# A change to a kernel

A Trainium2 kernel in Tile for eight cores. Each change is traced through the code before it is run; then its result is given, and at the end why.

## The inputs

From the reference program:

~~~python
kernel_name = 'mk_adaln_d1_jaxref_r8_1e1e9a'
~~~

The reference program's inputs, by name, type and shape, before any split over the cores:

~~~text
L0_attn_x: bfloat16 [8, 256, 128]
L0_attn_wq: bfloat16 [128, 128]
L0_attn_bq: bfloat16 [128]
L0_attn_wk: bfloat16 [128, 128]
L0_attn_bk: bfloat16 [128]
L0_attn_wv: bfloat16 [128, 128]
L0_attn_bv: bfloat16 [128]
L0_attn_wo: bfloat16 [128, 128]
L0_attn_bo: bfloat16 [128]
L0_ffn_Wqkv: bfloat16 [6, 128, 3072]
L0_ffn_q_scale: bfloat16 [6, 64]
L0_ffn_k_scale: bfloat16 [6, 64]
L0_ffn_Wo: bfloat16 [6, 1024, 128]
L0_ffn_ln_g: bfloat16 [6, 128]
L0_ffn_ln_b: bfloat16 [6, 128]
L0_ffn_W1: bfloat16 [6, 128, 682]
L0_ffn_b1: bfloat16 [6, 682]
L0_ffn_W2: bfloat16 [6, 341, 128]
L0_ffn_b2: bfloat16 [6, 128]
L0_c: bfloat16 [8, 128]
L0_wmod: bfloat16 [128, 768]
~~~

## The kernel

This version passes the check below.

~~~python
import math
import ml_dtypes
import numpy as np
from concourse import bass, mybir
DT = mybir.dt
AF = mybir.ActivationFunctionType
OP = mybir.AluOpType
BF = DT.bfloat16
F32 = DT.float32
DEPTH = 6
NEG = -1.0e30
def input_shard_spec():
    return {
        "L0_attn_x": (("core_a", "core_b", "hbm"), None, None),
        "L0_c": (("core_a", "core_b", "hbm"), None),
    }
def _bf(a):
    return np.asarray(a, np.float32).astype(ml_dtypes.bfloat16)
def _rotary():
    half = np.arange(0, 64, 2, dtype=np.float32)
    inv_freq = 1.0 / 10000.0 ** (half / 64)
    t = np.arange(256, dtype=np.float32)
    fr = (t[:, None] * inv_freq[None, :]).astype(np.float64)
    base = (half + 0.4 * 64) / (1.4 * 64)
    power = (t - 128) / 16
    sc = base[None, :].astype(np.float64) ** power[:, None]
    c, s = np.cos(fr), np.sin(fr)
    tabs = [c * sc, s * sc, c / sc, s / sc]
    return np.stack([np.tile(x.T, (4, 1)) for x in tabs], 1)
def _consts():
    p = np.arange(128)
    ident = np.eye(128)
    j, i = p[:, None], p[None, :]
    mdiag = np.where((i - j >= 0) & (i - j <= 32), 0.0, NEG)
    i2 = 128 + np.arange(32)[None, :]
    mprev = np.where((i2 - j >= 0) & (i2 - j <= 32), 0.0, NEG)
    ones = np.ones((128, 128))
    cen = ident - 1.0 / 128
    avg = ones / 128
    selS = np.zeros((128, 2, 32))
    bcR = np.zeros((128, 8, 128))
    for qk in range(2):
        for hh in range(4):
            selS[32 * hh : 32 * hh + 32, qk, 4 * qk + hh] = 1
            for g in range(4):
                bcR[32 * g + 4 * qk + hh, qk * 4 + g, 32 * hh : 32 * hh + 32] = 1
    selD = np.zeros((128, 4, 32))
    selD[:, 0, 4:] = 1
    bcD = np.zeros((128, 8, 128))
    bc1 = np.zeros((128, 4, 128))
    for h in range(16):
        selD[:, h // 4, h // 4] = 1
        row = 32 * (h % 4) + h // 4
        bcD[row, h // 2, 64 * (h % 2) : 64 * (h % 2) + 64] = 1
        bc1[row, h // 4, 32 * (h % 4) : 32 * (h % 4) + 32] = 1
    f2 = lambda a: a.reshape(128, -1)
    parts = dict(ident=ident, ones=ones, cen=cen, avg=avg, selD=f2(selD), bc1=f2(bc1), tabs=f2(_rotary()),
                 mdiag=mdiag, mprev=mprev, selS=f2(selS), bcR=f2(bcR), bcD=f2(bcD))
    off, o, arrs = {}, 0, []
    for k, v in parts.items():
        off[k] = (o, v.shape[1])
        o += v.shape[1]
        arrs.append(v)
    cb = _bf(np.concatenate(arrs, 1))
    nA = off["tabs"][0]
    r = p % 32
    q_ma = ((r < 8) | ((r >= 16) & (r < 24))) * 1.0
    q_mb = ((r >= 8) & (r < 16)) * 1.0
    q_one = ((r >= 16) & (r < 24)) * 1.0
    k_ma = np.where(r < 8, -2.0, ((r >= 8) & (r < 16)) * 1.0)
    k_mb = ((r >= 16) & (r < 24)) * 1.0
    k_one = ((r >= 8) & (r < 16)) * 1.0
    cf = np.concatenate(
        [cen, avg, ident, np.stack([q_ma, q_mb, q_one, k_ma, k_mb, k_one, np.full(128, 1e-5), np.full(128, 10 * math.log(2.0))], 1)], 1
    ).astype(np.float32)
    return cb, off, cf, nA
HOP = {"SP": 0, "PE": 200, "ACT": 175, "DVE": 150, "POOL": 160}
SAME = {"SP": 0, "PE": 0, "ACT": 140, "DVE": 0, "POOL": 20}
SETS = {"E": "natural_log_exp_and_others", "G": "gelu_and_others", "Q": "sqrt_and_others", "L": "silu_and_others"}
LOAD = 1283
PEC = 0.7
class View:
    def __init__(self, h, chain, region):
        self.h, self.chain, self.region = h, chain, region
    def __getitem__(self, ix):
        return View(self.h, self.chain + [("get", ix)], self.region)
    def rearrange(self, s, **k):
        return View(self.h, self.chain + [("rearrange", s, k)], self.region)
    def unsqueeze(self, i):
        return View(self.h, self.chain + [("unsqueeze", i)], self.region)
    def to_broadcast(self, s):
        return View(self.h, self.chain + [("bc", s)], self.region)
    def ap(self):
        a = self.h.tile()
        for c in self.chain:
            if c[0] == "get":
                a = a[c[1]]
            elif c[0] == "rearrange":
                a = a.rearrange(c[1], **c[2])
            elif c[0] == "unsqueeze":
                a = a.unsqueeze(c[1])
            else:
                a = a.to_broadcast(c[1])
        return a
    def cols(self):
        n = 1
        for a, b in self.region[1:]:
            n *= b - a
        return n
class H:
    def __init__(self, mk, shape, dtype, psum=False, avail=0, prev=None):
        self.mk, self.shape, self.dtype, self.psum, self.avail, self.prev = mk, shape, dtype, psum, avail, prev
        self.t = None
        self.log = []
    def tile(self):
        if self.t is None:
            self.t = self.mk()
        return self.t
    def __getitem__(self, ix):
        if not isinstance(ix, tuple):
            ix = (ix,)
        reg = []
        for d, n in enumerate(self.shape):
            if d < len(ix):
                if isinstance(ix[d], slice):
                    a, b, st = ix[d].indices(n)
                    reg.append((a, b if st == 1 else a + ((b - a - 1) // st) * st + 1))
                else:
                    reg.append((ix[d], ix[d] + 1))
            else:
                reg.append((0, n))
        return View(self, [("get", ix)], reg)
def _hit(a, b):
    return all(x[0] < y[1] and y[0] < x[1] for x, y in zip(a, b))
class Rec:
    def __init__(self):
        self.ops = []
        self.grp = None
    def add(self, eng, cost, fn, reads, writes, st=None, lat=None, alt=None):
        if self.grp is not None:
            g = self.grp
            assert g["eng"] in (None, eng)
            g["eng"] = eng
            g["cost"] += cost
            g["fns"].append(fn)
            g["r"] += reads
            g["w"] += writes
            return
        self._push(eng, cost, [fn], reads, writes, st)
        self.ops[-1]["lat"] = lat
        self.ops[-1]["alt"] = alt
    def _push(self, eng, cost, fns, reads, writes, st):
        i = len(self.ops)
        deps, hs, ready, war = {}, {}, 0, set()
        for v, w in [(x, False) for x in reads] + [(x, True) for x in writes]:
            h = v.h
            ready = max(ready, h.avail)
            if w and h.prev is not None:
                for j, _, _ in h.prev.log:
                    deps[j] = True
                    war.add(j)
            for j, reg, jw in h.log:
                if j != i and (w or jw) and _hit(reg, v.region):
                    deps[j] = True
                    if w and not h.psum:
                        war.add(j)
            hs[id(h)] = h
        if eng != "PE":
            for v in reads:
                if v.h.psum:
                    for j, _, jw in v.h.log:
                        if jw:
                            self.ops[j]["deps"] = list(set(self.ops[j]["deps"]) | {k for k in war if k < j})
        for v in reads:
            v.h.log.append((i, v.region, False))
        for v in writes:
            v.h.log.append((i, v.region, True))
        self.ops.append(dict(eng=eng, cost=cost, fns=fns, deps=list(deps), st=st, ready=ready, hs=list(hs.values()), lat=None, alt=None))
    def group(self):
        rec = self
        class G:
            def __enter__(s):
                rec.grp = dict(eng=None, cost=0, fns=[], r=[], w=[])
            def __exit__(s, *a):
                g, rec.grp = rec.grp, None
                if a[0] is None:
                    rec._push(g["eng"], g["cost"], g["fns"], g["r"], g["w"], None)
        return G()
def _hop(o, p, e=None):
    if o["lat"] is not None:
        return o["lat"]
    e = e or o["eng"]
    return SAME[e] if p["eng"] == e and p["alt"] is None else HOP[e]
def _schedule(ops, prio, pen, spare):
    n = len(ops)
    succ = [[] for _ in range(n)]
    npred = [0] * n
    for i, o in enumerate(ops):
        for j in o["deps"]:
            succ[j].append(i)
            npred[i] += 1
    users = {}
    for i, o in enumerate(ops):
        for h in o["hs"]:
            if h.psum:
                users[id(h)] = users.get(id(h), 0) + 1
    live, banks = {}, [0] * 6
    free = dict(SP=0, PE=0, ACT=0, DVE=0, POOL=0)
    cur = None
    rdy = [o["ready"] for o in ops]
    cand = {e: set() for e in free}
    def offer(i):
        cand[ops[i]["eng"]].add(i)
        if ops[i]["alt"] is not None:
            cand[ops[i]["alt"][0]].add(i)
    for i in range(n):
        if npred[i] == 0:
            offer(i)
    order, makespan = [], 0
    while len(order) < n:
        best = None
        for e, c in cand.items():
            lst = []
            for i in c:
                o = ops[i]
                s = max(free[e], rdy[i])
                need = sum(1 for h in o["hs"] if h.psum and id(h) not in live)
                if need:
                    if len(banks) < need:
                        continue
                    s = max(s, banks[need - 1])
                    if len(banks) - need < spare and prio[i] < o["hi"]:
                        continue
                mis = e == "ACT" and o["st"] is not None and o["st"] != cur
                if mis:
                    s = max(s, free[e] + LOAD)
                lst.append((s, i, mis))
            if not lst:
                continue
            s0 = min(x[0] for x in lst)
            k = max((prio[i] - (pen if mis else 0), -i, s, i) for s, i, mis in lst if s <= s0 + 60)
            if best is None or k[2] < best[0]:
                best = (k[2], k[3], e)
        if best is None:
            print("DBG", len(order), n, len(banks), len(live), {e: [(i, sum(1 for h in ops[i]["hs"] if h.psum)) for i in list(c)[:6]] for e, c in cand.items()})
            if spare:
                return _schedule(ops, prio, pen, 0)
            return None
        s, i, e = best
        o = ops[i]
        alt = e != o["eng"]
        for c in cand.values():
            c.discard(i)
        if o["st"] is not None:
            cur = o["st"]
        f = s + (o["alt"][1] if alt else o["cost"])
        free[e] = f
        makespan = max(makespan, f)
        for h in o["hs"]:
            if h.psum:
                if id(h) not in live:
                    live[id(h)] = users[id(h)]
                    banks.pop(0)
                live[id(h)] -= 1
                if live[id(h)] == 0:
                    banks.append(f + HOP[e])
                    banks.sort()
        order.append((s, i, alt))
        for j in succ[i]:
            rdy[j] = max(rdy[j], f + _hop(o, ops[j], e))
            npred[j] -= 1
            if npred[j] == 0:
                offer(j)
    return makespan, order
def _best_order(ops):
    n = len(ops)
    tail = [0] * n
    succ = [[] for _ in range(n)]
    for i, o in enumerate(ops):
        for j in o["deps"]:
            succ[j].append(i)
    for i in range(n - 1, -1, -1):
        t = 0
        for j in succ[i]:
            t = max(t, tail[j] + _hop(ops[i], ops[j]))
        tail[i] = t + ops[i]["cost"]
        ops[i]["hi"] = 0
    top = max(tail)
    best = None
    rng = np.random.default_rng(1)
    for it in range(TRIES):
        amp = 0 if it < 4 else [300, 1000, 2500][it % 3]
        pen = [2000, 0, 4000, 8000][it % 4]
        prio = [t + amp * z for t, z in zip(tail, rng.standard_normal(n))]
        r = _schedule(ops, prio, pen, it // 2 % 2)
        if r is not None and (best is None or r[0] < best[0]):
            best = r
    assert best is not None
    return top, best
TRIES = 12
def kernel(tc, ins, outs):
    nc = tc.nc
    out = outs[0]
    consts = _consts()
    cb_d = nc.inline_tensor(consts[0], "cb_tab")
    cf_d = nc.inline_tensor(consts[2], "cf_tab")
    with tc.sbuf_pool(name="res", bufs=1) as R:
        mine = R.tile([128, 2, 128], BF, name="mine")
        every = R.tile([128, 2, 8, 128], BF, name="every")
        flag = R.tile([1, 1], DT.int32, name="flag")
        _compute(tc, ins, consts, cb_d, cf_d, mine, flag, False)
        with tc.collective(replica_groups=[list(range(8))], shared_outs=[every[:]], sems=2) as cc:
            for s in range(2):
                cc.remote_dma_broadcast_einops(every[:, s], mine[:, s], remote_sem=cc.sems[s], repeat="R p f -> S p R f")
            for s in range(2):
                cc.wait_inc(cc.sems[s], 16, acquire=[every[:, s]])
        for s in range(2):
            nc.sync.dma_start(out=out[:, 128 * s : 128 * s + 128, :].rearrange("r p d -> p r d"), in_=every[:, s])
def _compute(tc, ins, consts, cb_d, cf_d, mine_t, flag_t, safe):
    nc = tc.nc
    pe_, act_, dve_, pool_, sp = nc.tensor, nc.scalar, nc.vector, nc.gpsimd, nc.sync
    cb_np, off, cf_np, nA = consts
    rec = Rec()
    W = tc.sbuf_pool(name="w", bufs=1)
    PSP = tc.psum_pool(name="ps", bufs=1)
    NB = 6
    wp, pp_ = W.__enter__(), PSP.__enter__()
    def wt(shape, dtype, name, avail=0):
        h = H(None, shape, dtype, avail=avail)
        h.t = wp.tile(shape, dtype, name=name)
        return h
    slots = {}
    def st_(shape, dtype, tag, bufs=1):
        L = slots.setdefault(tag, [])
        prev = L[-bufs] if len(L) >= bufs else None
        h = H(lambda: wp.tile(shape, dtype, name=tag, tag=tag, bufs=bufs), shape, dtype, prev=prev)
        L.append(h)
        return h
    def sm(shape=(128, 512), dtype=F32):
        shape = list(shape)
        return H(lambda: pp_.tile(shape, dtype, name="sm", tag="sm", bufs=NB), shape, dtype, psum=True)
    def ap(x):
        return x.ap() if isinstance(x, View) else x
    def rd(*a):
        return [x for x in a if isinstance(x, View)]
    def slow(*a):
        return any(x.h.psum or x.h.dtype != BF for x in a if isinstance(x, View) and x.cols() > 4)
    def mm(o, l, r, n=None, **k):
        n = o.cols() if n is None else n
        c = max(30, n * PEC) * (4 if r.h.dtype == F32 else 1)
        rec.add("PE", c, lambda: pe_.matmul(ap(o), ap(l), ap(r), **k), [l, r] + ([] if k.get("start") else [o]), [o])
    def tr(o, i, idn):
        rec.add("PE", 70, lambda: pe_.transpose(ap(o), ap(i), ap(idn)), [i, idn], [o])
    cur = dict(st=None)
    def act(st, o, i, f, **k):
        ptr = sum(isinstance(k.get(x), View) for x in ("bias", "scale"))
        cost = (51 if i.h.psum else 93) + 0.833 * o.cols() + 93 * ptr
        def go():
            if st is not None and cur["st"] != st:
                act_.preload_act_table_set(SETS[st])
                cur["st"] = st
            act_.activation(ap(o), ap(i), f, **{a: ap(b) for a, b in k.items()})
        rec.add("ACT", cost, go, rd(i, *k.values()), [o], st)
    def ev(o, i, first="ACT"):
        a = ("ACT", 51 + 0.833 * o.cols(), lambda: act_.copy(ap(o), ap(i)))
        d = ("DVE", 65 + 1.04 * o.cols(), lambda: dve_.tensor_copy(ap(o), ap(i)))
        if first == "DVE":
            a, d = d, a
        rec.add(*a, [i], [o], alt=d)
    def tt(o, a, b, op, eng="DVE"):
        c = 65 + o.cols() * (1.04 if slow(o, a, b) else 0.52) if eng == "DVE" else 25 + 2 * o.cols()
        e = dve_ if eng == "DVE" else pool_
        rec.add(eng, c, lambda: e.tensor_tensor(ap(o), ap(a), ap(b), op), [a, b], [o])
    def ts(o, a, s1, s2, op0, op1=None, eng="DVE"):
        c = 65 + o.cols() * (1.04 if slow(o, a) else 0.26) if eng == "DVE" else 200 + 2.7 * o.cols()
        e = dve_ if eng == "DVE" else pool_
        ex = () if op1 is None else (op1,)
        rec.add(eng, c, lambda: e.tensor_scalar(ap(o), ap(a), ap(s1), ap(s2), op0, *ex), rd(a, s1, s2), [o])
    def stt(o, a, s, b, op0, op1):
        rec.add("DVE", 130 + 1.04 * o.cols(), lambda: dve_.scalar_tensor_tensor(ap(o), ap(a), ap(s), ap(b), op0, op1), rd(a, s, b), [o])
    def cp(o, a, eng="DVE"):
        c = 65 + o.cols() * (1.04 if slow(o, a) else 0.26) if eng == "DVE" else 40 + 0.95 * o.cols()
        e = dve_ if eng == "DVE" else pool_
        rec.add(eng, c, lambda: e.tensor_copy(ap(o), ap(a)), [a], [o])
    def ms(o, v, eng="POOL"):
        e = dve_ if eng == "DVE" else pool_
        rec.add(eng, 60 + 0.5 * o.cols(), lambda: e.memset(ap(o), v), [], [o])
    def bc(v, shape):
        return v.to_broadcast(shape)
    grp = rec.group
    def load(dst, src, eng="SP"):
        n = dst.cols() * 256 // 300
        e = sp if eng == "SP" else act_
        rec.add(eng, max(380, n) if eng == "SP" else 380, lambda: e.dma_start(out=ap(dst), in_=src), [], [dst], None, 2000 + n)
    rowsA, rowsB = wt([32, 128], BF, "rowsA"), wt([64, 128], BF, "rowsB")
    ms(rowsA[:, :], 0.0, "DVE")
    NR, cnt = {}, {"A": 0, "B": 0}
    def put(name, n, src, w, eng):
        NR[name] = (w, cnt[w])
        r = rowsA if w == "A" else rowsB
        load(r[cnt[w] : cnt[w] + n, : src.shape[-1]], src, eng)
        cnt[w] += n
    xt = wt([128, 2, 128], BF, "xt")
    load(xt[:, :, :], ins["L0_attn_x"][0].rearrange("(b p) d -> p b d", p=128))
    put("c", 1, ins["L0_c"][:, :], "A", "ACT")
    for nm, step in (("bq", 1), ("bk", 2)):
        NR[nm] = ("A", cnt["A"])
        src = ins["L0_attn_" + nm][:].rearrange("(g h d) -> g h d", g=4, h=4)
        rv = rowsA[cnt["A"] : cnt["A"] + 4, :].rearrange("g (h e) -> g h e", h=4)
        for o in (0, 8 * step):
            load(rv[:, :, o : o + 8], src, "ACT" if nm == "bq" else "SP")
        cnt["A"] += 4
    cbA = wt([128, nA], BF, "cbA")
    load(cbA[:, :], cb_d[:, 0:nA], "ACT")
    cf = wt([128, cf_np.shape[1]], F32, "cf")
    load(cf[:, :], cf_d[:, :])
    wraw = wt([128, 3, 128], BF, "wraw")
    for i, nm in enumerate(("wq", "wk", "wv")):
        load(wraw[:, i, :], ins["L0_attn_" + nm][:, :])
    wmod = wt([128, 768], BF, "wmod")
    load(wmod[:, :], ins["L0_wmod"][:, :], "ACT")
    put("bv", 1, ins["L0_attn_bv"][:].unsqueeze(0), "B", "SP")
    put("bo", 1, ins["L0_attn_bo"][:].unsqueeze(0), "B", "SP")
    put("g", 6, ins["L0_ffn_ln_g"][:, :], "B", "SP")
    put("lb", 6, ins["L0_ffn_ln_b"][:, :], "B", "SP")
    for nm in ("q", "k"):
        NR[nm] = ("B", cnt["B"])
        src = ins[f"L0_ffn_{nm}_scale"][:, :].rearrange("l (a e) -> (l a) e", a=2).unsqueeze(1)
        load(rowsB[cnt["B"] : cnt["B"] + 12, :].rearrange("l (h e) -> l h e", h=4), src.to_broadcast([12, 4, 32]), "SP")
        cnt["B"] += 12
    cbB = wt([128, cb_np.shape[1] - nA], BF, "cbB")
    load(cbB[:, :], cb_d[:, nA:])
    wopad = wt([128, 16, 32], BF, "wopad")
    ms(wopad[:, :, 8:32], 0.0)
    load(wopad[:, :, 0:8], ins["L0_attn_wo"][:, :].rearrange("o (h d) -> o h d", h=16))
    wo_raw = wt([128, 128], BF, "wo_raw")
    load(wo_raw[:, :], ins["L0_attn_wo"][:, :])
    Wqk, Wv, Wp, Wo, W1, W2, b1r = [], [], [], [], [], [], []
    def weights(l):
        Wqk.append(st_([128, 2048], BF, "wqk", 2))
        load(Wqk[l][:, :], ins["L0_ffn_Wqkv"][l, :, 0:2048])
        Wv.append(wt([128, 1024], BF, f"wv{l}"))
        load(Wv[l][:, :], ins["L0_ffn_Wqkv"][l, :, 2048:3072])
        Wo.append(wt([128, 8, 128], BF, f"wo{l}"))
        W1.append(wt([128, 2, 384], BF, f"w1_{l}"))
        W2.append(wt([128, 3, 128], BF, f"w2_{l}"))
        b1r.append(st_([1, 2, 384], BF, "b1r", 2))
        ms(W1[l][:, :, 341:384], 0.0)
        ms(W2[l][64:128, 2, :], 0.0)
        ms(b1r[l][:, :, 341:384], 0.0)
        load(Wo[l][:, :, :], ins["L0_ffn_Wo"][l].rearrange("(a p) d -> p a d", p=128))
        load(W1[l][:, :, 0:341], ins["L0_ffn_W1"][l].rearrange("p (a f) -> p a f", a=2))
        load(b1r[l][0:1, :, 0:341], ins["L0_ffn_b1"][l : l + 1, :].rearrange("o (a f) -> o a f", a=2))
        load(W2[l][:, 0:2, :], ins["L0_ffn_W2"][l, 0:256].rearrange("(a p) d -> p a d", p=128))
        load(W2[l][0:85, 2, :], ins["L0_ffn_W2"][l, 256:341])
    def C(name, a=None, b=None):
        o, n = off[name]
        a = 0 if a is None else a
        b = n if b is None else b
        return cbA[:, o + a : o + b] if o < nA else cbB[:, o - nA + a : o - nA + b]
    def pack(l):
        w_ = wt([128, 4, 16, 32], BF, f"wp{l}")
        Wp.append(w_)
        for qk in range(2):
            src = Wqk[l][:, qk * 1024 : qk * 1024 + 1024].rearrange("p (h e) -> p h e", h=16)
            for hf in range(2):
                cp(w_[:, 2 * qk + hf], src[:, :, hf * 32 : hf * 32 + 32], "POOL")
    ident = C("ident")
    cenF, avgF, identF = cf[:, 0:128], cf[:, 128:256], cf[:, 256:384]
    cfc = lambda i: cf[:, 384 + i : 385 + i]
    EPS, LN10 = cfc(6), cfc(7)
    colA, colB = wt([128, 32], F32, "colA"), wt([128, 64], F32, "colB")
    for rows, cl, n in ((rowsA, colA, cnt["A"]), (rowsB, colB, cnt["B"])):
        tp = sm((128, 64), BF)
        tr(tp[:, :n], rows[:n, :], C("ident")[:n, :n])
        cp(cl[:, :n], tp[:, :n])
    def cols(nm, i=0, n=1):
        w, r = NR[nm]
        return (colA if w == "A" else colB)[:, r + i : r + i + n]
    col = cols
    colM = wt([128, 24], F32, "colM")
    assert NR["k"][1] == NR["q"][1] + 12
    cp(colM[:, :], cols("q", 0, 24))
    ts(colM[:, 1:24:2], colM[:, 1:24:2], -1.0, None, OP.mult)
    sc = wt([128, 1], BF, "sc")
    act("L", sc[:, :], col("c"), AF.Silu)
    pm = sm()
    with grp():
        for j in range(6):
            mm(pm[:, j : j + 1], wmod[:, j * 128 : (j + 1) * 128], sc[:, :], start=True, stop=True)
    mod = wt([128, 6], F32, "mod")
    cp(mod[:, :], pm[:, 0:6])
    ca1 = wt([128, 2], F32, "ca1")
    ts(ca1[:, :], mod[:, 1:5:3], 1.0, None, OP.add)
    gsg, gab = wt([128, 2], F32, "gsg"), wt([128, 2], F32, "gab")
    g2 = mod[:, 2:6:3]
    ts(gsg[:, :], g2, 0.0, None, OP.is_ge)
    ts(gsg[:, :], gsg[:, :], 2.0, -1.0, OP.mult, OP.add)
    ts(gab[:, :], g2, -1.0, None, OP.mult)
    tt(gab[:, :], gab[:, :], g2, OP.max)
    ts(gab[:, :], gab[:, :], 0.25, None, OP.max)
    tt(gab[:, :], gab[:, :], gsg[:, :], OP.mult)
    x0 = wt([128, 256], F32, "x0")
    tx = sm((128, 256), BF)
    with grp():
        for b in range(2):
            tr(tx[:, b * 128 : (b + 1) * 128], xt[:, b, :], ident)
    cp(x0[:, :], tx[:, :])
    def layernorm_mod(xin, n, gcol, bcol, o, tag):
        pc = sm()
        mm(pc[:, :n], cenF, xin, start=True, stop=True)
        sq = st_([128, n], F32, tag + "sq")
        act(None, sq[:, :], pc[:, :n], AF.Square)
        pv = sm()
        mm(pv[:, :n], avgF, sq[:, :], start=True, stop=True)
        lv = st_([128, n], F32, tag + "lv")
        act("E", lv[:, :], pv[:, :n], AF.Ln, bias=EPS)
        act("E", sq[:, :], lv[:, :], AF.Exp, scale=-0.5)
        tt(lv[:, :], pc[:, :n], sq[:, :], OP.mult)
        ts(o, lv[:, :], gcol, bcol, OP.mult, OP.add)
    h0 = wt([128, 256], BF, "h0")
    layernorm_mod(x0[:, :], 256, ca1[:, 0:1], mod[:, 0:1], h0[:, :], "lnA")
    wT = st_([128, 2, 16, 32], BF, "P1")
    wvT = wt([128, 128], BF, "wvT")
    woT = wt([128, 4, 128], BF, "woT")
    ms(wT[:, 0], 0.0)
    ms(wT[:, 1], 0.0)
    for i in range(3):
        tw = sm((128, 128), BF)
        tr(tw[:, :], wraw[:, i, :], ident)
        if i < 2:
            tv = tw[:, :].rearrange("p (h d) -> p h d", h=16)
            o2 = 8 if i == 0 else 16
            cp(wT[:, i, :, 0:8], tv)
            cp(wT[:, i, :, o2 : o2 + 8], tv)
        else:
            cp(wvT[:, :], tw[:, :])
    tw = sm((128, 4, 128), BF)
    with grp():
        for g in range(4):
            tr(tw[:, g, :], wopad[:, 4 * g : 4 * g + 4, :].rearrange("p h d -> p (h d)"), ident)
    cp(woT[:, :, :], tw[:, :, :])
    bvp = wt([128, 1], BF, "bvp")
    cp(bvp[:, :], col("bv"))
    two2 = sm((128, 128), BF)
    tr(two2[:, :], wo_raw[:, :], ident)
    woTd = wt([128, 128], BF, "woTd")
    cp(woTd[:, :], two2[:, :])
    pbo = sm()
    mm(pbo[:, 0:1], woTd[:, :], bvp[:, :], start=True, stop=True)
    gabo = wt([128, 1], F32, "gabo")
    ts(gabo[:, :], pbo[:, 0:1], col("bo"), gab[:, 0:1], OP.add, OP.mult)
    xpre = wt([128, 256], F32, "xpre")
    ts(xpre[:, :], x0[:, :], gabo[:, :], None, OP.add)
    bias8 = wt([128, 8], F32, "bias8")
    for i, nm in enumerate(("bq", "bk")):
        ts(bias8[:, 4 * i : 4 * i + 4], cols(nm, 0, 4), cfc(2 + 3 * i), None, OP.add)
    aug = st_([128, 2, 4, 256], BF, "rot1")
    for i in (1, 0):
        qa = st_([128, 4, 256], BF, *(("rb1", 1) if i else ("V0", 2)))
        wq_ = st_([128, 4, 256], BF, "V1" if i else "rb0")
        for c in range(2):
            pq = sm()
            with grp():
                for g in (2 * c, 2 * c + 1):
                    mm(pq[:, g % 2 * 256 : (g % 2 + 1) * 256], wT[:, i, 4 * g : 4 * g + 4, :].rearrange("p h d -> p (h d)"), h0[:, :], start=True, stop=True)
            for g in (2 * c, 2 * c + 1):
                act(None, qa[:, g, :], pq[:, g % 2 * 256 : (g % 2 + 1) * 256], AF.Identity, bias=bias8[:, 4 * i + g : 4 * i + g + 1])
            sl = slice(2 * c, 2 * c + 2)
            ts(wq_[:, sl], qa[:, sl], cfc(3 * i + 1), cfc(3 * i), OP.mult, OP.add)
            tt(aug[:, i, sl], qa[:, sl], wq_[:, sl], OP.mult)
    v1 = wt([128, 2, 16, 32], BF, "v1")
    ms(v1[:, 0], 0.0)
    ms(v1[:, 1], 0.0)
    pv1 = sm()
    with grp():
        for b in range(2):
            mm(pv1[:, b * 128 : (b + 1) * 128], h0[:, b * 128 : (b + 1) * 128], wvT[:, :], start=True, stop=True)
    for b in range(2):
        cp(v1[:, b, :, 0:8], pv1[:, b * 128 : (b + 1) * 128].rearrange("p (h d) -> p h d", h=16))
    x1 = wt([128, 256], F32, "x1")
    hX = wt([128, 256], F32, "hX")
    dtag = [["t1_0", "t2_0"], ["t1_1", "t2_1"]]
    dist = [[None, None], [None, None]]
    for qb in range(2):
        for c in range(2):
            d = st_([128, 4, 2, 2, 128], BF, dtag[qb][c])
            dist[qb][c] = d
            ps = [sm() for _ in range(4)]
            with grp():
                for gi in range(2):
                    for kb in range(2):
                        for hh in range(4):
                            r = slice(32 * hh, 32 * hh + 32)
                            o = (gi * 2 + kb) * 128
                            mm(
                                ps[hh][:, o : o + 128],
                                aug[r, 1, 2 * c + gi, kb * 128 : (kb + 1) * 128],
                                aug[r, 0, 2 * c + gi, qb * 128 : (qb + 1) * 128],
                                n=40,
                                start=True,
                                stop=True,
                                skip_group_check=True,
                            )
            for hp in range(2):
                d2 = st_([128, 2, 512], F32, ["P0", "qkb0"][hp])
                for h_ in range(2):
                    ts(d2[:, h_, :], ps[2 * hp + h_][:, :], 1e-12, None, OP.max)
                act("Q", d[:, 2 * hp : 2 * hp + 2].rearrange("p a b c d -> p (a b c d)"), d2[:, :, :].rearrange("p a b -> p (a b)"), AF.Sqrt)
    nsq = [i for i, o in enumerate(rec.ops) if o["st"] == "Q"]
    D1 = wt([128, 256], F32, "D1")
    for qb in range(2):
        tq = slice(128 * qb, 128 * qb + 128)
        for c in range(2):
            dv = dist[qb][c][:, :].rearrange("p a b c d -> p (a b c d)")
            act("E", dv, dv, AF.Exp, scale=-1.0)
            rec.ops[-1]["deps"] = list(set(rec.ops[-1]["deps"] + nsq))
        pd = sm()
        po = sm()
        o1s = st_([128, 4, 128], BF, f"o1s{qb}")
        for c in range(2):
            d = dist[qb][c]
            with grp():
                for gi in range(2):
                    g = 2 * c + gi
                    for kb in range(2):
                        for hh in range(4):
                            mm(po[32 * hh : 32 * hh + 32, g * 128 : g * 128 + 128], v1[:, kb, 4 * g + hh, :], d[:, hh, gi, kb, :], n=40, start=kb == 0, stop=kb == 1, skip_group_check=True)
                    for kb in range(2):
                        for hh in range(4):
                            mm(pd[32 * hh : 32 * hh + 32, 0:128], C("selD", 32 * g, 32 * g + 32), d[:, hh, gi, kb, :], n=40, start=g + kb == 0, stop=g == 3 and kb == 1, skip_group_check=True)
            ev(o1s[:, 2 * c : 2 * c + 2].rearrange("p a b -> p (a b)"), po[:, 256 * c : 256 * c + 256])
        r1f, r1 = st_([128, 128], F32, f"lr{qb}"), st_([128, 128], BF, f"rr{qb}")
        act("E", r1f[:, :], pd[:, 0:128], AF.Ln)
        act("E", r1[:, :], r1f[:, :], AF.Exp, scale=-1.0)
        ts(D1[:, tq], pd[:, 0:128], 2.0**-60, 2.0**60, OP.max, OP.min)
        rb1 = sm()
        with grp():
            for g in range(4):
                mm(rb1[:, g * 128 : (g + 1) * 128], C("bc1", 128 * g, 128 * g + 128), r1[:, :], start=True, stop=True)
        o1n = st_([128, 4, 128], BF, f"o1n{qb}")
        tt(o1n[:, :].rearrange("p a b -> p (a b)"), o1s[:, :].rearrange("p a b -> p (a b)"), rb1[:, :], OP.mult)
        py1 = sm()
        with grp():
            for g in range(4):
                mm(py1[:, 0:128], woT[:, g, :], o1n[:, g, :], start=g == 0, stop=g == 3)
        stt(x1[:, tq], py1[:, 0:128], gab[:, 0:1], xpre[:, tq], OP.mult, OP.add)
    xsA = [wt([128, 272], BF, f"xsA{i}") for i in range(2)]
    xsF = [wt([128, 272], BF, f"xsF{i}") for i in range(2)]
    for t in xsA + xsF:
        ms(t[64:128, 0:1], 0.0)
    X = []
    for s in range(2):
        h = H(None, [128, 512], F32)
        h.psum_src = True
        h.t = pp_.tile([128, 512], F32, name=f"X{s}")
        X.append(h)
    b2r = wt([1, DEPTH, 128], BF, "b2r")
    load(b2r[0:1, :, :], ins["L0_ffn_b2"][:, :].unsqueeze(0))
    def xout(s, dst, st=None):
        ev(dst[0:64, 128 * s : 128 * s + 128], X[s][0:64, 0:128], "ACT")
        ev(dst[64:128, 128 * s + 1 : 128 * s + 129], X[s][64:128, 0:128], "DVE")
    for s in range(2):
        tq = slice(128 * s, 128 * s + 128)
        layernorm_mod(x1[:, tq], 128, ca1[:, 1:2], mod[:, 3:4], hX[:, tq], f"lnB{s}")
        mm(X[s][:, 0:128], identF, hX[:, tq], start=True, stop=False, skip_group_check=True)
        cp(xsA[0][0:64, 128 * s : 128 * s + 128], hX[0:64, tq])
        cp(xsA[0][64:128, 128 * s + 1 : 128 * s + 129], hX[64:128, tq])
    tvs = C("tabs").rearrange("p (k t) -> p k t", k=4)
    tabA, tabB = [], []
    def tables(l):
        a = st_([128, 4, 256], BF, "tabA", 2)
        b = st_([128, 4, 256], BF, "tabB", 2)
        tabA.append(a)
        tabB.append(b)
        for qk, nm in enumerate(("q", "k")):
            for hf in range(2):
                ca = cols(nm, 2 * l + hf)
                cm = colM[:, 12 * qk + 2 * l + hf : 12 * qk + 2 * l + hf + 1]
                tt(a[:, 2 * qk + hf, :], tvs[:, 2 * qk, :], bc(ca, [128, 256]), OP.mult, "POOL")
                tt(b[:, 2 * qk + hf, :], tvs[:, 2 * qk + 1, :], bc(cm, [128, 256]), OP.mult, "POOL")
    lbB = []
    def ffnprep(l):
        t = st_([128, 128], BF, "lbB", 2)
        lbB.append(t)
        cp(t[:, :], bc(col("lb", l), [128, 128]), "POOL")
    Dall = wt([128, 2 * DEPTH, 128], F32, "Dall")
    okacc = wt([128, 128], F32, "okacc")
    k0z = wt([128, 2, 4, 4, 128], BF, "k0z")
    for i in range(2):
        ms(k0z[:, i], 0.0)
    LO, HI = 2.0**-58, 2.0**58
    def track(d, first):
        t = st_([128, 128], F32, "okt", 1)
        ts(t[:, :], d, HI, None, OP.is_lt, eng="POOL")
        u = st_([128, 128], F32, "oku", 1)
        ts(u[:, :], d, LO, None, OP.is_gt, eng="POOL")
        if first:
            tt(okacc[:, :], t[:, :], u[:, :], OP.mult, "POOL")
        else:
            tt(t[:, :], t[:, :], u[:, :], OP.mult, "POOL")
            tt(okacc[:, :], okacc[:, :], t[:, :], OP.mult, "POOL")
    V0 = [None]
    def attn(l, s):
        tk = slice(128 * s, 128 * s + 128)
        xw = xsA[l % 2][:, tk]
        qkb = st_([128, 4, 4, 128], BF, f"qkb{s}")
        sq = st_([128, 4, 4, 128], BF, f"P{s}")
        t1 = st_([128, 4, 4, 128], BF, f"t1_{s}")
        t2 = st_([128, 4, 4, 128], BF, f"t2_{s}")
        rot = st_([128, 4, 4, 128], BF, f"rot{s}")
        pn = sm()
        for qk in range(2):
            ql = slice(2 * qk, 2 * qk + 2)
            for hf in range(2):
                i = 2 * qk + hf
                pq = sm()
                with grp():
                    for g in range(4):
                        mm(pq[:, g * 128 : (g + 1) * 128], Wp[l][:, i, 4 * g : 4 * g + 4, :].rearrange("p h e -> p (h e)"), xw, start=True, stop=True)
                ev(qkb[:, i].rearrange("p b c -> p (b c)"), pq[:, :])
            tt(sq[:, ql], qkb[:, ql], qkb[:, ql], OP.mult, "POOL")
            tt(t1[:, ql], qkb[:, ql], bc(tabA[l][:, ql, tk].unsqueeze(2), [128, 2, 4, 128]), OP.mult)
            tt(t2[:, ql], qkb[:, ql], bc(tabB[l][:, ql, tk].unsqueeze(2), [128, 2, 4, 128]), OP.mult)
            tt(rot[:, 2 * qk], t1[:, 2 * qk], t2[:, 2 * qk + 1], OP.add)
            tt(rot[:, 2 * qk + 1], t1[:, 2 * qk + 1], t2[:, 2 * qk], OP.add)
        with grp():
            for qk in (1, 0):
                for hf in range(2):
                    for g in range(4):
                        mm(pn[32 * g : 32 * g + 32, 0:128], C("selS", 32 * qk, 32 * qk + 32), sq[:, 2 * qk + hf, g, :], n=40, start=qk == 1 and hf == 0, stop=qk == 0 and hf == 1, skip_group_check=True)
        nf = st_([128, 128], F32, f"nf{s}")
        ts(nf[:, :], pn[:, 0:128], 1e-24, None, OP.max)
        lr = st_([128, 128], F32, f"lr{s}")
        act("E", lr[:, :], nf[:, :], AF.Ln, scale=float(2.0**20))
        rr = st_([128, 128], BF, f"rr{s}")
        act("E", rr[:, :], lr[:, :], AF.Exp, scale=-0.5, bias=LN10)
        rb = st_([128, 2, 512], BF, f"rb{s}")
        for qk in range(2):
            prb = sm()
            with grp():
                for g in range(4):
                    t = qk * 4 + g
                    mm(prb[:, g * 128 : (g + 1) * 128], C("bcR", 128 * t, 128 * t + 128), rr[:, :], start=True, stop=True)
            ev(rb[:, qk], prb[:, :])
            r4 = rot[:, 2 * qk : 2 * qk + 2].rearrange("p h g t -> p h (g t)")
            tt(r4, r4, bc(rb[:, qk].unsqueeze(1), [128, 2, 512]), OP.mult)
        if s == 0:
            for hh in range(4):
                r = slice(32 * hh, 32 * hh + 32)
                for hf in range(2):
                    cp(k0z[r, hf, :, hh, 96:128], rot[r, 2 + hf, :, 96:128], "POOL")
        V = st_([128, 1024], BF, f"V{s}", 2 - s)
        for c in range(2):
            pv = sm()
            mm(pv[:, :], xw, Wv[l][:, c * 512 : (c + 1) * 512], start=True, stop=True)
            ev(V[:, c * 512 : (c + 1) * 512], pv[:, :], "DVE")
        if s == 0:
            V0[0] = V
        P = st_([128, 4, 4, 128], BF, f"P{s}")
        PP = st_([128, 16, 32], BF, "PP") if s == 1 else None
        md = C("mdiag").unsqueeze(1)
        ps = [sm() for _ in range(4)]
        with grp():
            for hh in range(4):
                mm(ps[hh][:, :], ident, bc(md, [128, 4, 128]), start=True, stop=False, skip_group_check=True)
            for g in range(4):
                for hf in range(2):
                    for hh in range(4):
                        r = slice(32 * hh, 32 * hh + 32)
                        mm(ps[hh][:, g * 128 : (g + 1) * 128], rot[r, 2 + hf, g, :], rot[r, hf, g, :], n=30, start=False, stop=g == 3 and hf == 1, skip_group_check=True)
        for hh in range(4):
            act("E", P[:, hh].rearrange("p b c -> p (b c)"), ps[hh][:, :], AF.Exp, scale=8.0)
        if s == 1:
            pp = sm()
            mp = C("mprev").unsqueeze(1)
            with grp():
                mm(pp[:, 0:512], ident, bc(mp, [128, 16, 32]), start=True, stop=False, skip_group_check=True)
                for hh in range(4):
                    for g in range(4):
                        for hf in range(2):
                            h = 4 * g + hh
                            mm(pp[:, h * 32 : (h + 1) * 32], k0z[:, hf, g, hh, :], rot[:, hf, g, 0:32], start=False, stop=h == 15 and hf == 1, skip_group_check=True)
            act("E", PP[:, :].rearrange("p b c -> p (b c)"), pp[:, 0:512], AF.Exp, scale=8.0)
        pdn = sm()
        with grp():
            for g in range(4):
                for hh in range(4):
                    mm(pdn[32 * hh : 32 * hh + 32, 0:128], C("selD", 32 * g, 32 * g + 32), P[:, hh, g, :], n=40, start=g == 0, stop=s == 0 and g == 3, skip_group_check=True)
            if s == 1:
                for g in range(4):
                    for hh in range(4):
                        mm(pdn[32 * hh : 32 * hh + 32, 0:32], C("selD", 32 * g, 32 * g + 32), PP[:, 4 * g + hh, :], n=20, start=False, stop=g == 3, skip_group_check=True)
        rdf = st_([128, 128], F32, f"rdf{s}")
        act("E", rdf[:, :], pdn[:, 0:128], AF.Ln)
        rd_ = st_([128, 128], BF, f"rd{s}")
        act("E", rd_[:, :], rdf[:, :], AF.Exp, scale=-1.0)
        ts(Dall[:, 2 * l + s, :], pdn[:, 0:128], 2.0**-60, 2.0**60, OP.max, OP.min)
        track(Dall[:, 2 * l + s, :], l + s == 0)
        os_ = st_([128, 1024], BF, f"t1_{s}")
        on = st_([128, 1024], BF, f"t2_{s}")
        for c in range(2):
            po = sm()
            with grp():
                for h in range(8 * c, 8 * c + 8):
                    g, hh = h // 4, h % 4
                    pr, half = h // 2 % 4, h % 2
                    o = po[64 * half : 64 * half + 64, pr * 128 : (pr + 1) * 128]
                    mm(o, V[:, h * 64 : h * 64 + 64], P[:, hh, g, :], n=80, start=True, stop=s == 0, skip_group_check=True)
                    if s == 1:
                        mm(po[64 * half : 64 * half + 64, pr * 128 : pr * 128 + 32], V0[0][:, h * 64 : h * 64 + 64], PP[:, h, :], n=40, start=False, stop=True, skip_group_check=True)
            ev(os_[:, c * 512 : (c + 1) * 512], po[:, :])
        for c in range(2):
            prd = sm()
            with grp():
                for pr in range(4):
                    t = 4 * c + pr
                    mm(prd[:, pr * 128 : (pr + 1) * 128], C("bcD", 128 * t, 128 * t + 128), rd_[:, :], start=True, stop=True)
            tt(on[:, c * 512 : (c + 1) * 512], os_[:, c * 512 : (c + 1) * 512], prd[:, :], OP.mult)
            with grp():
                for pr in range(4 * c, 4 * c + 4):
                    mm(X[s][:, 0:128], Wo[l][:, pr, :], on[:, pr * 128 : (pr + 1) * 128], start=False, stop=pr == 7, skip_group_check=True)
        xout(s, xsF[l % 2])
    def ffn(l, s):
        xw = xsF[l % 2][:, 128 * s : 128 * s + 128]
        pc = sm()
        mm(pc[:, 0:128], C("cen"), xw, start=True, stop=True)
        sq = st_([128, 128], BF, f"fsq{s}")
        act(None, sq[:, :], pc[:, 0:128], AF.Square)
        pv = sm()
        mm(pv[:, 0:128], C("avg"), sq[:, :], start=True, stop=True)
        ipv = len(rec.ops) - 1
        lv = st_([128, 128], F32, f"flv{s}")
        act("E", lv[:, :], pv[:, 0:128], AF.Ln, bias=EPS)
        rs = st_([128, 128], F32, f"frs{s}")
        act("E", rs[:, :], lv[:, :], AF.Exp, scale=-0.5)
        xn = st_([128, 128], BF, f"fxn{s}")
        stt(xn[:, :], pc[:, 0:128], col("g", l), rs[:, :], OP.mult, OP.mult)
        phs = [sm(), sm()]
        for a in (1, 0):
            with grp():
                for t in range(3):
                    o = phs[a][:, t * 128 : (t + 1) * 128]
                    mm(o, b1r[l][0:1, a, t * 128 : (t + 1) * 128], C("ones")[0:1, :], start=t == 0, stop=False, skip_group_check=True)
                    mm(o, W1[l][:, a, t * 128 : (t + 1) * 128], lbB[l][:, :], start=False, stop=False, skip_group_check=True)
            rec.ops[-1]["deps"].append(ipv)
            with grp():
                for t in range(3):
                    o = phs[a][:, t * 128 : (t + 1) * 128]
                    mm(o, W1[l][:, a, t * 128 : (t + 1) * 128], xn[:, :], start=False, stop=t == 2, skip_group_check=True)
        ge = st_([128, 384], BF, f"ge{s}")
        act("G", ge[:, :], phs[1][:, 0:384], AF.Gelu)
        u = st_([128, 3, 128], BF, f"u{s}")
        tt(u[:, :].rearrange("p a b -> p (a b)"), phs[0][:, 0:384], ge[:, :], OP.mult)
        with grp():
            mm(X[s][:, 0:128], b2r[0:1, l, :], C("ones")[0:1, :], start=False, stop=False, skip_group_check=True)
            for t in range(3):
                mm(X[s][:, 0:128], W2[l][:, t, :], u[:, t, :], start=False, stop=t == 2, skip_group_check=True)
        if l < DEPTH - 1:
            xout(s, xsA[(l + 1) % 2])
    mine = H(None, [128, 2, 128], BF)
    mine.t = mine_t
    weights(0)
    pack(0)
    tables(0)
    for l in range(DEPTH):
        for s in range(2):
            attn(l, s)
            if s == 0:
                ffnprep(l)
                if l + 1 < DEPTH:
                    weights(l + 1)
                    pack(l + 1)
                    tables(l + 1)
            ffn(l, s)
    for s in range(2):
        fo = st_([128, 128], BF, f"fo{s}")
        stt(fo[:, :], X[s][:, 0:128], gab[:, 1:2], x1[:, 128 * s : 128 * s + 128], OP.mult, OP.add)
        tf = sm((128, 128), BF)
        tr(tf[:, :], fo[:, :], ident)
        cp(mine[:, s, :], tf[:, :])
    E = mybir.EngineType
    if safe:
        order = [(i, i, False) for i in range(len(rec.ops))]
    else:
        top, (span, order) = _best_order(rec.ops)
        print("model", top, span)
        for e in ("PE", "ACT", "DVE", "POOL"):
            print(e, sum(o["cost"] for o in rec.ops if o["eng"] == e))
    order = sorted(order)
    with tc.manual_schedule(engines={E.PE, E.Activation, E.DVE, E.Pool, E.SP}):
        for _, i, alt in order:
            for f in [rec.ops[i]["alt"][2]] if alt else rec.ops[i]["fns"]:
                f()
    PSP.__exit__(None, None, None)
    W.__exit__(None, None, None)
~~~

## The check

Each version is built for the chip and then run in the instruction-level simulator with its race detector on. The run must end, and the outputs must be finite and agree with the reference within bounds. A version can fail by a data race, a semaphore race, a deadlock, NaN or inf, wrong values, a read of memory that it has not written, or a refusal by the build. The simulator fills memory that was never written with NaN and refuses most reads of bytes that still belong to an earlier tile. Tile gives a tile its slot at its first write; tiles of one tag take their slots in the order in which the code first writes them, while other ready work may be reordered; a deadlock over slots is found when the kernel is built. The race detector takes semaphore waits and drains, with what follows from them, as order. Queue order serves between TensorE's matmuls and transposes, except in the row-tile case below; on another engine it does not order a compute instruction's write after an earlier compute instruction's read, whatever the distance. It also counts as data races, when nothing orders them, two engines on one PSUM bank and 32-partition quadrant, reads included; two matmuls from different row tiles of one tiling mode into one bank and quadrant; and two Pool instructions in which different Q7 cores both read or both write the same 16 partitions, the cores being counted from each operand's start partition. A wait on an engine's compute instruction covers its earlier compute instructions. Most reads of SBUF or PSUM bytes last written under another tensor's name are refused, padding included.

## Change 1, to the kernel above

~~~diff
--- before.py
+++ after.py
@@ -78,7 +78,8 @@
 SAME = {"SP": 0, "PE": 0, "ACT": 140, "DVE": 0, "POOL": 20}
 SETS = {"E": "natural_log_exp_and_others", "G": "gelu_and_others", "Q": "sqrt_and_others", "L": "silu_and_others"}
 LOAD = 1283
-PEC = 0.7
+PEC = 0.45
+WARM = 0.6
 class View:
     def __init__(self, h, chain, region):
         self.h, self.chain, self.region = h, chain, region
@@ -111,6 +112,7 @@
     def __init__(self, mk, shape, dtype, psum=False, avail=0, prev=None):
         self.mk, self.shape, self.dtype, self.psum, self.avail, self.prev = mk, shape, dtype, psum, avail, prev
         self.t = None
+        self.nm = "sm"
         self.log = []
     def tile(self):
         if self.t is None:
@@ -136,6 +138,7 @@
     def __init__(self):
         self.ops = []
         self.grp = None
+        self.stream = None
     def add(self, eng, cost, fn, reads, writes, st=None, lat=None, alt=None):
         if self.grp is not None:
             g = self.grp
@@ -175,7 +178,7 @@
             v.h.log.append((i, v.region, False))
         for v in writes:
             v.h.log.append((i, v.region, True))
-        self.ops.append(dict(eng=eng, cost=cost, fns=fns, deps=list(deps), st=st, ready=ready, hs=list(hs.values()), lat=None, alt=None))
+        self.ops.append(dict(eng=eng, cost=cost, fns=fns, deps=list(deps), st=st, ready=ready, hs=list(hs.values()), lat=None, alt=None, nm=writes[0].h.nm, stream=self.stream))
     def group(self):
         rec = self
         class G:
@@ -224,6 +227,12 @@
             for i in c:
                 o = ops[i]
                 s = max(free[e], rdy[i])
+                if o["alt"] is not None:
+                    e2, c2, c1 = o["eng"], o["cost"], o["alt"][1]
+                    if e == e2:
+                        e2, c1, c2 = o["alt"][0], c2, c1
+                    if max(free[e2], rdy[i]) + c2 < s + c1:
+                        continue
                 need = sum(1 for h in o["hs"] if h.psum and id(h) not in live)
                 if need:
                     if len(banks) < need:
@@ -291,13 +300,14 @@
     for it in range(TRIES):
         amp = 0 if it < 4 else [300, 1000, 2500][it % 3]
         pen = [2000, 0, 4000, 8000][it % 4]
-        prio = [t + amp * z for t, z in zip(tail, rng.standard_normal(n))]
+        lead = [0, 3000, 6000, 10000, 15000][it % 5]
+        prio = [t + amp * z + (lead if o["stream"] == 0 else 0) for t, z, o in zip(tail, rng.standard_normal(n), ops)]
         r = _schedule(ops, prio, pen, it // 2 % 2)
         if r is not None and (best is None or r[0] < best[0]):
             best = r
     assert best is not None
     return top, best
-TRIES = 12
+TRIES = 60
 def kernel(tc, ins, outs):
     nc = tc.nc
     out = outs[0]
@@ -328,12 +338,14 @@
     def wt(shape, dtype, name, avail=0):
         h = H(None, shape, dtype, avail=avail)
         h.t = wp.tile(shape, dtype, name=name)
+        h.nm = name
         return h
     slots = {}
     def st_(shape, dtype, tag, bufs=1):
         L = slots.setdefault(tag, [])
         prev = L[-bufs] if len(L) >= bufs else None
         h = H(lambda: wp.tile(shape, dtype, name=tag, tag=tag, bufs=bufs), shape, dtype, prev=prev)
+        h.nm = tag
         L.append(h)
         return h
     def sm(shape=(128, 512), dtype=F32):
@@ -346,8 +358,7 @@
     def slow(*a):
         return any(x.h.psum or x.h.dtype != BF for x in a if isinstance(x, View) and x.cols() > 4)
     def mm(o, l, r, n=None, **k):
-        n = o.cols() if n is None else n
-        c = max(30, n * PEC) * (4 if r.h.dtype == F32 else 1)
+        c = n * PEC if n is not None else max(30, o.cols() * PEC) * (4 if r.h.dtype == F32 else 1)
         rec.add("PE", c, lambda: pe_.matmul(ap(o), ap(l), ap(r), **k), [l, r] + ([] if k.get("start") else [o]), [o])
     def tr(o, i, idn):
         rec.add("PE", 70, lambda: pe_.transpose(ap(o), ap(i), ap(idn)), [i, idn], [o])
@@ -649,21 +660,21 @@
     xsF = [wt([128, 272], BF, f"xsF{i}") for i in range(2)]
     for t in xsA + xsF:
         ms(t[64:128, 0:1], 0.0)
-    X = []
-    for s in range(2):
-        h = H(None, [128, 512], F32)
-        h.psum_src = True
-        h.t = pp_.tile([128, 512], F32, name=f"X{s}")
-        X.append(h)
+    XB = H(None, [128, 512], F32)
+    XB.t = pp_.tile([128, 512], F32, name="X")
+    XB.nm = "X"
+    X = [XB[:, 0:128], XB[:, 128:256]]
+    XR = lambda s, a, b: XB[a:b, 128 * s : 128 * s + 128]
+    warm = pp_.tile([128, 512], F32, name="warm")
     b2r = wt([1, DEPTH, 128], BF, "b2r")
     load(b2r[0:1, :, :], ins["L0_ffn_b2"][:, :].unsqueeze(0))
     def xout(s, dst, st=None):
-        ev(dst[0:64, 128 * s : 128 * s + 128], X[s][0:64, 0:128], "ACT")
-        ev(dst[64:128, 128 * s + 1 : 128 * s + 129], X[s][64:128, 0:128], "DVE")
+        ev(dst[0:64, 128 * s : 128 * s + 128], XR(s, 0, 64), "ACT")
+        ev(dst[64:128, 128 * s + 1 : 128 * s + 129], XR(s, 64, 128), "DVE")
     for s in range(2):
         tq = slice(128 * s, 128 * s + 128)
         layernorm_mod(x1[:, tq], 128, ca1[:, 1:2], mod[:, 3:4], hX[:, tq], f"lnB{s}")
-        mm(X[s][:, 0:128], identF, hX[:, tq], start=True, stop=False, skip_group_check=True)
+        mm(X[s], identF, hX[:, tq], start=s == 0, stop=False, skip_group_check=True)
         cp(xsA[0][0:64, 128 * s : 128 * s + 128], hX[0:64, tq])
         cp(xsA[0][64:128, 128 * s + 1 : 128 * s + 129], hX[64:128, tq])
     tvs = C("tabs").rearrange("p (k t) -> p k t", k=4)
@@ -681,6 +692,7 @@
                 tt(b[:, 2 * qk + hf, :], tvs[:, 2 * qk + 1, :], bc(cm, [128, 256]), OP.mult, "POOL")
     lbB = []
     def ffnprep(l):
+        rec.stream = None
         t = st_([128, 128], BF, "lbB", 2)
         lbB.append(t)
         cp(t[:, :], bc(col("lb", l), [128, 128]), "POOL")
@@ -702,6 +714,7 @@
             tt(okacc[:, :], okacc[:, :], t[:, :], OP.mult, "POOL")
     V0 = [None]
     def attn(l, s):
+        rec.stream = s
         tk = slice(128 * s, 128 * s + 128)
         xw = xsA[l % 2][:, tk]
         qkb = st_([128, 4, 4, 128], BF, f"qkb{s}")
@@ -742,6 +755,7 @@
                 for g in range(4):
                     t = qk * 4 + g
                     mm(prb[:, g * 128 : (g + 1) * 128], C("bcR", 128 * t, 128 * t + 128), rr[:, :], start=True, stop=True)
+            irb = len(rec.ops) - 1
             ev(rb[:, qk], prb[:, :])
             r4 = rot[:, 2 * qk : 2 * qk + 2].rearrange("p h g t -> p h (g t)")
             tt(r4, r4, bc(rb[:, qk].unsqueeze(1), [128, 2, 512]), OP.mult)
@@ -764,6 +778,8 @@
         with grp():
             for hh in range(4):
                 mm(ps[hh][:, :], ident, bc(md, [128, 4, 128]), start=True, stop=False, skip_group_check=True)
+        rec.ops[-1]["deps"].append(irb)
+        with grp():
             for g in range(4):
                 for hf in range(2):
                     for hh in range(4):
@@ -819,9 +835,10 @@
             tt(on[:, c * 512 : (c + 1) * 512], os_[:, c * 512 : (c + 1) * 512], prd[:, :], OP.mult)
             with grp():
                 for pr in range(4 * c, 4 * c + 4):
-                    mm(X[s][:, 0:128], Wo[l][:, pr, :], on[:, pr * 128 : (pr + 1) * 128], start=False, stop=pr == 7, skip_group_check=True)
+                    mm(X[s], Wo[l][:, pr, :], on[:, pr * 128 : (pr + 1) * 128], start=False, stop=pr == 7, skip_group_check=True)
         xout(s, xsF[l % 2])
     def ffn(l, s):
+        rec.stream = s
         xw = xsF[l % 2][:, 128 * s : 128 * s + 128]
         pc = sm()
         mm(pc[:, 0:128], C("cen"), xw, start=True, stop=True)
@@ -853,11 +870,12 @@
         u = st_([128, 3, 128], BF, f"u{s}")
         tt(u[:, :].rearrange("p a b -> p (a b)"), phs[0][:, 0:384], ge[:, :], OP.mult)
         with grp():
-            mm(X[s][:, 0:128], b2r[0:1, l, :], C("ones")[0:1, :], start=False, stop=False, skip_group_check=True)
+            mm(X[s], b2r[0:1, l, :], C("ones")[0:1, :], start=False, stop=False, skip_group_check=True)
             for t in range(3):
-                mm(X[s][:, 0:128], W2[l][:, t, :], u[:, t, :], start=False, stop=t == 2, skip_group_check=True)
+                mm(X[s], W2[l][:, t, :], u[:, t, :], start=False, stop=t == 2, skip_group_check=True)
         if l < DEPTH - 1:
             xout(s, xsA[(l + 1) % 2])
+    rec.stream = None
     mine = H(None, [128, 2, 128], BF)
     mine.t = mine_t
     weights(0)
@@ -875,7 +893,7 @@
             ffn(l, s)
     for s in range(2):
         fo = st_([128, 128], BF, f"fo{s}")
-        stt(fo[:, :], X[s][:, 0:128], gab[:, 1:2], x1[:, 128 * s : 128 * s + 128], OP.mult, OP.add)
+        stt(fo[:, :], X[s], gab[:, 1:2], x1[:, 128 * s : 128 * s + 128], OP.mult, OP.add)
         tf = sm((128, 128), BF)
         tr(tf[:, :], fo[:, :], ident)
         cp(mine[:, s, :], tf[:, :])
@@ -888,8 +906,15 @@
         for e in ("PE", "ACT", "DVE", "POOL"):
             print(e, sum(o["cost"] for o in rec.ops if o["eng"] == e))
     order = sorted(order)
+    pe_end = 0
     with tc.manual_schedule(engines={E.PE, E.Activation, E.DVE, E.Pool, E.SP}):
-        for _, i, alt in order:
+        for s, i, alt in order:
+            if rec.ops[i]["eng"] == "PE":
+                gap = s - pe_end
+                if not safe and pe_end and gap > 350:
+                    for _ in range(int(gap * WARM / 213)):
+                        pe_.matmul(warm[:], ap(ident), cbB.t[:, 0:512], start=True, stop=True, skip_group_check=True)
+                pe_end = s + rec.ops[i]["cost"]
             for f in [rec.ops[i]["alt"][2]] if alt else rec.ops[i]["fns"]:
                 f()
     PSP.__exit__(None, None, None)
~~~

### Trace

1. The hunks in order.
- `PEC = 0.45`, `TRIES = 60`: scheduler cost model and search length; `WARM = 0.6`: number of filler matmuls.
- `H.nm`, `Rec.stream`, new `nm` and `stream` keys in the op dict: bookkeeping on every op.
- `_schedule`: an op with an `alt` is skipped on the engine that would finish later.
- `_best_order`: a `lead` of up to 15000 for ops with `stream == 0`.
- `mm` cost: explicit `n` drops the floor and the fp32 factor.
- X: two PSUM tiles become one, `XB`, with columns 0:128 and 128:256; the first matmul has `start=s == 0`. A new PSUM tile `warm`.
- `attn`: `irb`, and the score group is split into a mask group and a QK group.
- `ffn`, `fo`: X operands rewritten.
- Emission loop: filler matmuls into `warm`.

2. Bookkeeping. `nm=writes[0].h.nm` needs at least one write per op and `nm` on every H. Each builder passes `[o]` or `[dst]`; groups collect `w` from their matmuls. `H.__init__` sets "sm", so `mine` has it too. `rec.stream` exists from `Rec.__init__`. Closed.

3. The alt test: could both engines skip one op, leaving `best` None? On the primary engine the swap gives `c1 = cost`, `c2 = alt cost`; on the alternate, `e2 = o["eng"]`, `c2 = cost`, `c1 = alt cost`. Each skips only when the other is strictly smaller, so both cannot skip. Closed by the `<`.

4. PSUM space. Before: 6 `sm` banks, X0, X1, total 8. After: 6 `sm`, X at 128 x 512 fp32 = 2 KiB per partition = one bank, `warm` one bank, total 8. It fits the 8 banks.

5. The split mask group. It takes four `sm` banks at once, as the old group did. Could the holder block the matmuls that make `rot`? `irb` is the index of the last `prb` group (qk = 1), which follows the pn group and the q and k groups; the mask group gets `deps.append(irb)`. After it, the QK group needs only `rot`, made by DVE from `rb`, and allocates nothing. The other stream has two banks and waits; `_schedule` counts the banks and drops an order that cannot finish. In the sorted order a bank is reused only after `f + HOP[e]`, so its releasing op is emitted earlier. A duplicate entry in `deps` is counted in both `succ` and `npred`. QK reads the ps view because `start=False`, so it follows the mask. No deadlock here.

6. Row tiles. In QK, row tile hh still writes its own bank `ps[hh]`. The filler has K = 128 and its own bank. In X, the K = 1 `b2r` matmul is the only row-tiled one, always at row 0. No two row tiles of one mode meet in a bank.

7. The shared X bank, engines. PE may write columns 128:256 while ACT evacuates columns 0:128; ACT may read X[0] while DVE reads X[1]. `Rec` records no edge between disjoint columns. Tile, though, serializes any two engines on one bank within a tensor, reads included; the D1 code relies on the same when ACT (`AF.Ln`) and DVE (`ts(D1...)`) both read `pd`. The two halves of one `xout` are partitions 0:64 and 64:128, different quadrants. Cost is time, not a race.

8. The shared X bank, written bits. The PSUM page of the Trainium skill says that a `first_mm` matmul clears the bits of the whole 2 KiB bank over its quadrants, and that a later matmul without it overwrites where the bit is clear. With s = 0 first: `start=True` clears all 512 columns and writes 0:128; s = 1 with `start=False` finds clear bits on 128:256 and overwrites. All later matmuls accumulate. Does a `start=False` first write to unwritten columns read garbage? `phs` does this already with `start=t == 0` for t = 1, 2; clear bits mean overwrite. Good in this order.

9. Can s = 1 come first? `_hit` on columns 0:128 and 128:256 is false, so no recorded edge orders the two initial matmuls. If s = 1 ran first, the later `start=True` of s = 0 would clear its bits and, on a chip, the next Wo matmul into X[1] would overwrite the residual: wrong values there. The order comes from priorities. The tail of stream 0 includes the extra step rot, `k0z` copy on POOL (about 162 + 160), then the `pp` group of stream 1 (230 + 32 x 30 = 1190, heavier than QK at 432). So the stream 0 start has the larger tail by roughly 320. Its `Exp` and po ops for qb = 0 also have lower indices. With amp 0 it goes first; with amp 1000 or 2500 the noise can invert it. Orders that start stream 1 first leave it waiting at `pp` for `k0z`, so a smallest-makespan pick leans to stream 0. Likely right, not guaranteed by any line.

10. Operands of the filler. `warm[:]` is PSUM fp32 128 x 512, `ap(ident)` is bf16 128 x 128 from cbA, `cbB.t[:, 0:512]` is bf16 from cbB (3296 columns). Legal, N = 512, one bank. Nothing reads `warm`. `s` and `pe_end` are numbers from the schedule.

11. Who writes cbB before the first filler? `load(cbB[:, :], ...)` on SP. No dependency ties filler to it in `Rec`; only emission order does. The filler fires only after a first PE op (`pe_end` nonzero) and a gap above 350. The first PE op needs `ident`: cbA on ACT ends at 380 and has latency 2000 + 983, so about 3363 at the earliest.

12. When is the cbB load emitted? Most SP loads are ready at 0 and go by priority. Tail of cbB: cost 2812, latency 4812, POOL table 537 + 160, about 8300 above the t1 op of layer 0. Well above it: xt, two bk, cf, wq, wk, wv, seven loads of 380, so a start near 2660. Near it: wopad at about 8250, bv at about 7700, Wqk at about 7260. With small noise cbB starts near 2660 to 3040, before 3363. The first gap is at the layer norm, about 4200 to 5300, since x0 must return through DVE. Strong noise could push cbB past that (Wqk alone adds 1747), giving a read before the write. Emitted in the usual order, Tile sees the DMA write and makes PE wait for it.

13. Deadlock from that wait: the SP loads ahead of cbB are first-use loads or wait on a memset, none on PE. Closed.

14. Weighing. Operands, banks, waits and allocation close. Two dependencies rest on the chosen schedule: X[0] `start` before X[1] (step 9) and cbB load before filler (step 12). Both lean to the good side through tail lengths, neither is certain to fail. The riskiest new access is the s = 1 first matmul into XB; what carries it is `start=s == 0` together with the longer tail of stream 0. The forecast is a pass, with wrong values as the chief alternative.

Verdict before the run: it passes the check (chance of passing: 69 in 100).

### Result

The version read memory that it had not written, or went out of bounds.

~~~text
concourse.bass_interp.WorkerFailure: Worker process crashed during simulation: 1 (exit code 1), 2 (exit code 1), 3 (exit code 1), 4 (exit code 1), 5 (exit code 1), 7 (exit code 1), 8 (exit code 1)
Worker 1 raised RuntimeError: Attempt to read data for sbuf tensor cbB_113 (id: 15) accessed memory that's uninitialized
(The other workers' errors are in this exception's `raised`, and on stderr.)
~~~

## Trying a fix

Steps 11 and 12 name it: the uninitialized read of cbB_113 (id 15), printed for worker 1, is the filler's `cbB.t[:, 0:512]`, ahead of the load. The filler needs bytes that every first PE op awaits: cbA. Step 9's X start is the same slip and gets an edge.

~~~diff
--- before.py
+++ after.py
@@ -676,4 +676,8 @@
         layernorm_mod(x1[:, tq], 128, ca1[:, 1:2], mod[:, 3:4], hX[:, tq], f"lnB{s}")
         mm(X[s], identF, hX[:, tq], start=s == 0, stop=False, skip_group_check=True)
+        if s == 0:
+            ix0 = len(rec.ops) - 1
+        else:
+            rec.ops[-1]["deps"].append(ix0)
         cp(xsA[0][0:64, 128 * s : 128 * s + 128], hX[0:64, tq])
         cp(xsA[0][64:128, 128 * s + 1 : 128 * s + 129], hX[64:128, tq])
@@ -914,5 +918,5 @@
                 if not safe and pe_end and gap > 350:
                     for _ in range(int(gap * WARM / 213)):
-                        pe_.matmul(warm[:], ap(ident), cbB.t[:, 0:512], start=True, stop=True, skip_group_check=True)
+                        pe_.matmul(warm[:], ap(ident), cbA.t[:, 0:512], start=True, stop=True, skip_group_check=True)
                 pe_end = s + rec.ops[i]["cost"]
             for f in [rec.ops[i]["alt"][2]] if alt else rec.ops[i]["fns"]:
~~~

cbA has 1152 columns, filled by one DMA, and any first PE op depends on that load, so it is emitted before a filler. Columns 0:512 are then written. The new edge points backward and X counts no `sm` bank, so it adds no cycle. The order search may choose another order; the remaining risk is a bank or slot fault around the split mask group. A pass is expected. Chance of passing: 84 in 100.

The patched version passed the check.

The run confirms that a filler reading cbA meets no unwritten bytes; the patched version was not run on a chip. This cures the fault and keeps the fillers. Neither hunk was run alone, so the X edge is not proven necessary. It gives up only the scheduler's freedom to start the second half of X first. No further filler operand needs mending.

## Why change 1 failed

The deciding rule, that unwritten bytes may as a rule not be read, is the checker's. The filler is issued straight from the emission loop and is no op in `Rec`, so no entry in `deps` covers it, and Tile adds no wait for a write that has not yet been emitted. Before the change every cbB read went through `C(...)` and a recorded dependency, which protected it. By the code a chip would not be harmed: the filler writes only `warm`, its own bank, which nothing reads.

The trace in hindsight. Steps 12 and 14 went wrong. Step 11 had "only emission order does", and step 12 even wrote "giving a read before the write", yet step 14 ranked this below a pass because both unrecorded dependencies "lean to the good side". Step 14 also named the s = 1 first matmul into XB as the riskiest access, and wrong values as the chief alternative; the fault was the filler's read.

Step 12 compared cbB with wopad, bv and Wqk only. The loads bo, g, lb, q and k also fill `rowsB`, whose single transpose reads all its rows, so they share bv's tail: six loads of 380 lie within noise of cbB. `TRIES = 60` gives amplitudes 1000 or 2500 to 38 tries, so "small noise" was the rarer case.

The load of `wo_raw` was left out too: it reaches `pbo` through `woTd`, so its tail is close to bv's.

Step 9 was right that no line ordered the two first X matmuls. The patched version records that order with `ix0`, so its pass does not show whether priorities alone would have kept it.

To carry over. When a change emits instructions outside the recorder that supplies dependencies, check that each operand's write is emitted earlier on every order the scheduler may choose. A likely priority order does not count as a guarantee.
